# A change to a kernel

A Trainium2 kernel in raw Bass. Each change is traced through the code before it is run; then its result is given, and at the end why.

## The inputs

The reference program's inputs, by name, type and shape:

~~~text
x: float32 [50000, 96]
src: int32 [50000]
dst: int32 [50000]
edge_attr_32: float32 [50000, 32]
L0_gnn_W: float32 [96, 96]
L0_gnn_b: float32 [96]
L1_gnn_W1_msg: float32 [96, 96]
L1_gnn_W1_edge: float32 [32, 96]
L1_gnn_W1_root: float32 [96, 96]
L1_gnn_b1: float32 [96]
L1_gnn_W2_msg: float32 [96, 96]
L1_gnn_W2_edge: float32 [32, 96]
L1_gnn_W2_root: float32 [96, 96]
L1_gnn_b2: float32 [96]
L2_gnn_W: float32 [96, 96]
L2_gnn_b: float32 [96]
L3_gnn_W: float32 [96, 96]
L3_gnn_att_src: float32 [96]
L3_gnn_att_dst: float32 [96]
L3_gnn_bias: float32 [96]
~~~

## The kernel

This version passes the check below. Parts that the changes do not touch are left out, as marked.

~~~python
import numpy as np
import concourse.bass as bass
from concourse import mybir
from contextlib import ExitStack
F32 = mybir.dt.float32
I32 = mybir.dt.int32
F16 = mybir.dt.float16
ALU = mybir.AluOpType
ACT = mybir.ActivationFunctionType
D = 96
DE = 32
Q = 8
# ... lines 13 to 15 left out
LATE = 43
K = 391
KP = K + K % 2
NP = 128 * K
EP = NP
NCH = (K + Q - 1) // Q
FIX = K
TR = EP + 128
YW = D + 2
# ... lines 25 to 44 left out
def tiles(c):
    return min(Q, K - c * Q) if c < NCH else 1
def cols(c):
    first = c * Q if c < NCH else FIX
    return slice(first, first + tiles(c))
def rows(table, c):
    if c < NCH:
        return table[0:EP, :].rearrange("(p k) d -> p k d", p=128)[:, cols(c), :]
    return table[EP:TR, :].rearrange("(p k) d -> p k d", k=1)
STARTS = [b * Q for b in range(NCH - 1)] + [NCH * Q - 8, NCH * Q - 4, NCH * Q - 2, K, K + 1]
NL = len(STARTS) - 2
def width(c):
    return STARTS[c + 1] - STARTS[c]
def span(c):
    return slice(STARTS[c], STARTS[c + 1])
# ... lines 60 to 65 left out
def place(G, c):
    slot, first = STARTS[c] // Q % G.shape[1], STARTS[c] % Q
# ... lines 68 to 71 left out
    def __init__(self, k, name, slots, first=0):
        self.first = first
# ... lines 74 to 85 left out
def select_head(dve, k, F, tile, w):
    dve.tensor_scalar(F[:, 0, 0:w], F[:, 0, 0:w], k.head_early[:, 0:1], None, ALU.mult)
    dve.drain()
    for c in range(NCH - 1, NL):
        for q in range(width(c)):
            at = STARTS[c] + q
# ... lines 92 to 100 left out
    for first, last in zip(firsts, lasts):
# ... lines 102 to 133 left out
def segment_kernel(nc, x, src_k, dst_ext, dst_before, starts, edge_k, W0, b0, W1m, W1e, W1r, b1, W2m, W2e, W2r, b2,
                   Wg, bg, Wa, att, ba, out):
    ctx = ExitStack()
    with ctx:
        def sb(name, shape, dt=F32):
            return ctx.enter_context(nc.sbuf_tensor(name, shape, dt))
        def sem(name):
            return ctx.enter_context(nc.semaphore(name))
        dram = lambda name, shape: nc.dram_tensor(name, shape, F32).ap()
        xs = dram("xs", (NP, YW))
        t1, r1 = dram("t1", (TR, D)), dram("r1", (TR, D))
        t2, r2 = dram("t2", (TR, D)), dram("r2", (TR, D))
        t3 = dram("t3", (TR, 2 * D))
        t4 = dram("t4", (TR, D + 2))
        h0, h1, h2, h3 = (dram(f"h{i}", (128 * LATE_COL, w)) for i, w in enumerate((YW, D, 2 * D, YW)))
        h1b = dram("h1b", (128 * LATE_COL, D))
        xraw = dram("xraw", (128 * RAW * Q, D))
        k = Kept()
        k.sem = sem
        first, second, third, fourth, fifth = (ctx.enter_context(Stage(nc)) for _ in range(5))
        k.ident = sb("ident", [128, 128])
        k.before = sb("before", [128, 128])
        k.iota_lo = sb("iota_lo", [128, KP], F16)
        k.iota_hi = sb("iota_hi", [128, 128], F16)
        k.pid = sb("pid", [128, 1])
        k.pid_k = sb("pid_k", [128, 1])
        k.eps = sb("eps", [128, 1])
        k.msg_eps = sb("msg_eps", [128, 1])
        k.src = sb("src", [128, K], I32)
        k.nidx = sb("nidx", [128, K + 1], I32)
        k.dstf = sb("dstf", [128, K])
        k.next_same = sb("next_same", [128, K])
        k.dead = sb("dead", [128, K])
        k.lastok = sb("lastok", [128, K])
        k.cont = sb("cont", [128, K])
        k.restart = sb("restart", [128, K])
        k.carry_from = sb("carry_from", [128, 128])
        k.carry_into = sb("carry_into", [128, 128])
        k.through = sb("through", [D, 128])
        k.has_dead = sb("has_dead", [128, 1])
        k.no_carry = sb("no_carry", [128, 1])
        k.hrow = sb("hrow", [128, 1], I32)
        k.head_early = sb("head_early", [128, 1])
        k.raw_factor = sb("raw_factor", [128, RAW * Q])
        k.dst_in = sem("dst_in")
# ... lines 179 to 185 stand in the diff
        second.close()
        layer1(nc, k, fourth, third, "b", t2, r2, h1b, edge_k, W2e, (t3,), None)
        k.own = sb("own", [128, K + 1, 2])
        third.close()
        layer2(nc, k, fifth, fourth, t3, h2, t4, Wg, bg, Wa, att, ba)
        fourth.close()
        layer3(nc, k, fifth, t4, h3, out)
def numbering(nc, k, stage, src_k, dst_ext, x, xraw):
    EXACT = 3
    ctx = ExitStack()
    with ctx:
        def sb(name, shape, dt=F32):
            return ctx.enter_context(nc.sbuf_tensor("nu_" + name, shape, dt))
        def ps(name):
            return ctx.enter_context(nc.psum_tensor("nu_" + name, [128, 512], F32))
        def sem(name):
            return stage.sem("nu_" + name)
        dcur = sb("dcur", [128, K], I32)
        dnext = sb("dnext", [128, K], I32)
        last = sb("last", [128, K])
        lasti = sb("lasti", [128, K], I32)
        upto = sb("upto", [128, K])
        lasts = sb("lasts", [128, K])
        offs = sb("offs", [128, 1])
        g = sb("g", [128, K])
        hi = sb("hi", [128, K])
        lo = sb("lo", [128, K])
        t = sb("t", [128, K])
        ti = sb("ti", [128, K], I32)
        amount = sb("amount", [128, 2, K], I32)
        moving = sb("moving", [128, K], I32)
        moved = sb("moved", [128, BITS, K], I32)
        from_lo = sb("from_lo", [128, K])
        hot_lo = sb("hot_lo", [128, 2, Q, KP], F16)
        hot_hi = sb("hot_hi", [128, 2, Q, 128], F16)
        half_all = sb("half_all", [128, 1])
        nid = sb("nid", [128, K])
        summed = sb("summed", [128, K])
# ... lines 224 to 228 left out
        psC, psU, psO = ps("psC"), ps("psU"), ps("psO")
# ... lines 230 to 249 left out
        block = ctx.enter_context(nc.Block())
# ... lines 251 to 299 left out
        def _(dve):
# ... lines 301 to 345 left out
            for c in range(NCH):
# ... lines 347 to 351 left out
                n = tiles(c)
                dve.tensor_tensor(hot_hi[:, c % 2, 0:n, :], k.iota_hi[:, :].unsqueeze(1).to_broadcast([128, n, 128]),
                                  hi[:, cols(c)].unsqueeze(2).to_broadcast([128, n, 128]), ALU.is_equal)\
# ... lines 355 to 360 left out
            dve.tensor_tensor_scan(summed[:, :], psC[:, 0:K], g[:, :], 0.0, ALU.add, ALU.max)
# ... lines 362 to 367 left out
            dve.tensor_copy(fp[:, :], psO[:, 1:2])
            dve.drain()
            dve.scalar_tensor_tensor(zero_nodes[:, :], summed[:, :], fp[:, 0:1], nid[:, :],
                                     ALU.add, ALU.add).then_inc(listed, 1)
            dve.wait_ge(windows, 16)
            for b in reversed(range(BITS)):
                step = 1 << b
                dve.copy_predicated(E[:, step:K][:, ::-1], moved[:, b, step:K][:, ::-1], E[:, 0:K - step][:, ::-1])
                dve.drain()
            dve.copy_predicated(E[:, :], lasti[:, :], k.dstf[:, :])
            dve.drain()
            dve.tensor_copy(k.nidx[:, 0:K], E[:, :])
            dve.tensor_copy(k.nidx[:, FIX:FIX + 1], k.dstf[:, 0:1])
        @block.scalar
        def _(act):
            act.wait_ge(consts, 7)
            act.wait_ge(keyed, 1)
            for c in range(NCH):
                if c >= 2:
                    act.wait_ge(tallied, c - 1)
                for q in range(EXACT, tiles(c)):
                    made = act.activation(hot_lo[:, c % 2, q, :], k.iota_lo[:, :], ACT.Sign,
                                          bias=from_lo[:, c * Q + q:c * Q + q + 1])
                made.then_inc(upto_ready, 1)
        @block.tensor
        def _(pe):
            pe.wait_ge(consts, 7)
            pe.wait_ge(totals, 1)
            pe.matmul(psO[:, 0:1], k.before[:, :], upto[:, K - 1:K], start=True, stop=True).then_inc(offsets, 1)
            for c in range(NCH):
                pe.wait_ge(hot_ready, c + 1)
                for q in range(EXACT):
                    pe.matmul(psC[:, 0:KP], hot_hi[:, c % 2, q, :], hot_lo[:, c % 2, q, :],
                              start=c + q == 0, stop=c == NCH - 1 and q == EXACT - 1)
                pe.wait_ge(upto_ready, c + 1)
                for q in range(EXACT, tiles(c)):
                    done = pe.matmul(psU[:, 0:KP], hot_hi[:, c % 2, q, :], hot_lo[:, c % 2, q, :],
                                     start=c == 0 and q == EXACT, stop=c == NCH - 1 and q == tiles(c) - 1)
# ... lines 406 to 412 stand in the diff
    YRING = 4
    HELD_BACK = 36
    TILES = RAW * Q
    GROUPS = TILES // HOT
    LOOKS = 3
    ctx = ExitStack()
    with ctx:
        def sb(name, shape, dt=F32):
            return ctx.enter_context(nc.sbuf_tensor("en_" + name, shape, dt))
        def ps(name, banks=1):
            return ctx.enter_context(nc.psum_tensor("en_" + name, [128, banks * 512], F32))
        def sem(name):
            return stage.sem("en_" + name)
        dprev = sb("dprev", [128, 1], I32)
        ends = sb("ends", [128, 2, 128], I32)
        f = sb("f", [128, K + 1])
        s_hi = sb("s_hi", [128, K])
        s_from = sb("s_from", [128, K])
        hi = sb("hi", [128, K + 1])
        lo = sb("lo", [128, K + 1])
        t = sb("t", [128, K + 1])
        ti = sb("ti", [128, K + 1], I32)
        dcol = sb("dcol", [128, 1])
        late_dead = sb("late_dead", [128, 1])
        late_junk = sb("late_junk", [128, K - LATE_COL])
        pid_1 = sb("pid_1", [128, 1])
        after = sb("after", [128, 128])
# ... lines 440 to 446 stand in the diff
        picked = sb("picked", [128, LOOKS, KP], F16)
        table = sb("table", [128, 2, 2, KP], F16)
        low_bits = sb("low_bits", [128, K], I32)
        y = sb("y", [128, YRING, Q, YW])
        spare = k.O[:, HELD_BACK * Q:LATE * Q, :].rearrange("p a b -> p (a b)")
        turned_hi = k.O[:, LATE * Q:K, :].rearrange("p a b -> p (a b)")[:, 0:TILES * 64].bitcast(F16)
        halves = lambda at, n: spare[:, at // 2:(at + n) // 2].bitcast(F16)
        width = 2 * HOT * KP
        hots = lambda c: min(HOT, K - c * HOT) if c < NHOT else 1
        hot_at = lambda c: c * HOT if c < NHOT else FIX
        hot_s_lo = halves(0, width).rearrange("p (u q j) -> p u q j", u=2, q=HOT)
        hot_lo = halves(width, width).rearrange("p (u q j) -> p u q j", u=2, q=HOT)
        hot_s_hi, hot_hi, hot_hi_p = (
            halves(2 * width + i * 2 * HOT * 128, 2 * HOT * 128).rearrange("p (u q j) -> p u q j", u=2, q=HOT)
            for i in range(3))
# ... lines 462 to 468 stand in the diff
        s_signs = sem("s_signs")
        s_hot = sem("s_hot")
        s_tallied = sem("s_tallied")
        hot = sem("hot")
        weighted_p = sem("weighted_p")
        weighted_lo = sem("weighted_lo")
        tallied = sem("tallied")
        ident_ready = sem("ident_ready")
        src_turned = sem("src_turned")
        src_copied = sem("src_copied")
        tabled = sem("tabled")
        spread = sem("spread")
        looked = sem("looked")
        raw_rooted = sem("raw_rooted")
        floored = sem("floored")
        rooted = sem("rooted")
        placed_rows = sem("placed_rows")
        x_in = [sem(f"x_in{u}") for u in range(YRING)]
        scaled = sem("scaled")
# ... lines 488 to 500 stand in the diff
                    sp.wait_ge(x_out[u], 16 * (c // YRING))
                sp.dma_start(y[:, u, 0:tiles(c), 0:D], rows(x, c)).then_inc(x_in[u], 16)
            for c in range(YRING - 1):
                load(c)
            for c in range(NCH):
                sp.wait_ge(scaled, c + 1)
                sp.wait_ge(headed, c + 1)
                sp.dma_start(rows(xs, c), y[:, c % YRING, 0:tiles(c), :]).then_inc(x_out[c % YRING], 16)
                if c + YRING - 1 < NCH:
                    load(c + YRING - 1)
            for u in range(YRING):
                sp.wait_ge(x_out[u], 16 * rounds(NCH, u, YRING))
        @block.gpsimd
        def _(pool):
            pool.memset(after[:, :], 1.0).then_inc(consts, 1)
            pool.wait_ge(consts, 1)
            pool.affine_select(out=after[:, :], in_=after[:, :], compare_op=ALU.is_gt, fill=0.0,
                               base=0, pattern=[[-1, 128]], channel_multiplier=1).then_inc(consts, 1)
            for c in range(LATE):
                if c >= RING:
                    pool.wait_ge(placed[c % RING], 128 * (c // RING))
                if c == HELD_BACK:
                    pool.wait_ge(s_tallied, NHOT)
                    pool.wait_ge(tallied, NHOT + 1)
                for q in range(tiles(c)):
                    at = cols(c).start + q
                    pool.indirect_dma_start(k.O[:, at, :], None, x,
                                            bass.IndirectOffsetOnAxis(k.nidx[:, at:at + 1], 0))\
                        .then_inc(placed[c % RING], 16)
        @block.vector
        def _(dve):
            dve.tensor_copy(ident_16[:, :], k.ident[:, :]).then_inc(ident_ready, 1)
            dve.memset(table[:, :, :, :], 0.0)
            dve.tensor_copy(psI[:, 0:KP // 2], k.iota_lo[:, :].bitcast(F32))
            dve.tensor_copy(psI[:, KP // 2:KP // 2 + 64], k.iota_hi[:, :].bitcast(F32))
            dve.tensor_copy(f[:, 0:K], k.src[:, :])
            dve.drain()
            split(dve, f[:, 0:K], s_hi[:, :], lo[:, 0:K], t[:, 0:K], ti[:, 0:K])
# ... lines 539 to 545 stand in the diff
            dve.memset(k.cont[:, 0:1], 0.0)
            dve.drain()
            dve.tensor_copy(t[:, 1:K], k.cont[:, 1:K])
            dve.tensor_copy(t[:, 0:1], k.no_carry[:, :])
            dve.drain()
            dve.tensor_tensor_scan(f[:, 0:K], t[:, 0:K], t[:, 0:K], 1.0, ALU.mult, ALU.mult)
            dve.tensor_scalar(k.no_carry[:, :], k.no_carry[:, :], -1.0, BIG, ALU.add, ALU.mult)
            dve.drain()
            dve.tensor_scalar(t[:, 0:K], k.next_same[:, :], -1.0, 1.0, ALU.mult, ALU.add)
            dve.tensor_scalar(k.restart[:, :], k.cont[:, :], -1.0, BIG, ALU.add, ALU.mult)
            dve.drain()
            dve.tensor_tensor(k.dead[:, :], f[:, 0:K], t[:, 0:K], ALU.mult)
            dve.drain()
            dve.tensor_tensor(k.lastok[:, :], t[:, 0:K], k.dead[:, :], ALU.subtract)
            dve.scalar_tensor_tensor(hi[:, 0:K], k.dead[:, :], 1.0, k.iota_lo[:, 0:K], ALU.mult, ALU.mult,
                                     accum_out=dcol[:, :])
            dve.scalar_tensor_tensor(lo[:, 0:K], k.dead[:, :], 1.0, k.dead[:, :], ALU.mult, ALU.mult,
                                     accum_out=k.has_dead[:, :])
            dve.scalar_tensor_tensor(late_junk[:, :], k.dead[:, LATE_COL:K], 1.0, k.dead[:, LATE_COL:K],
                                     ALU.mult, ALU.mult, accum_out=late_dead[:, :])
            dve.tensor_scalar(row[:, :], k.dead[:, :], -1.0, 1.0, ALU.mult, ALU.add)
            dve.drain()
            dve.tensor_scalar(k.head_early[:, :], late_dead[:, :], -1.0, 1.0, ALU.mult, ALU.add)
            dve.drain()
            dve.tensor_tensor(dcol[:, :], dcol[:, :], k.head_early[:, :], ALU.mult)
            dve.tensor_scalar(pid_1[:, :], k.pid[:, :], 1.0, None, ALU.add)
            dve.tensor_copy(f[:, :], k.nidx[:, :])
            dve.drain()
            split(dve, f[:, :], hi[:, :], lo[:, :], t[:, :], ti[:, :])
            dve.drain()
            dve.scalar_tensor_tensor(hi[:, 0:K], hi[:, 0:K], 1.0, row[:, :], ALU.add, ALU.mult)
            dve.scalar_tensor_tensor(hi[:, FIX:FIX + 1], hi[:, FIX:FIX + 1], 1.0, k.has_dead[:, :],
                                     ALU.add, ALU.mult)
            dve.drain()
            dve.tensor_scalar(hi[:, :], hi[:, :], -1.0, None, ALU.add)
            dve.drain()
            for c in range(NHOT + 1):
                u, n = c % 2, hots(c)
                at = slice(hot_at(c), hot_at(c) + n)
                alike = lambda keys: (iota_hi.unsqueeze(1).to_broadcast([128, n, 128]),
                                      keys[:, at].unsqueeze(2).to_broadcast([128, n, 128]), ALU.is_equal)
# ... lines 587 to 594 left out
                    weight = float(c * HOT + q + 1) if c < NHOT else pid_1[:, 0:1]
                    made = dve.tensor_scalar(hot_lo[:, u, q, :], iota_lo, lo[:, at.start + q:at.start + q + 1],
                                             weight, ALU.is_equal, ALU.mult)
                made.then_inc(weighted_lo, 1)
            def write_table(i, values):
                dve.tensor_copy(ti[:, 0:K], values)
                dve.drain()
                dve.tensor_scalar(low_bits[:, :], ti[:, 0:K], 255, None, ALU.bitwise_and)
                dve.drain()
                dve.tensor_copy(table[:, i, 1, 0:K], low_bits[:, :])
                dve.tensor_tensor(table[:, i, 0, 0:K], values, low_bits[:, :], ALU.subtract).then_inc(tabled, 1)
            def look(n):
                i, tile = n // TILES, n % TILES
                dve.wait_ge(spread, n + 1)
                dve.scalar_tensor_tensor(picked[:, n % LOOKS, 0:K], k.iota_lo[:, 0:K], s_lo[:, tile:tile + 1], psL[n % 2][:, 0:K],
                                         ALU.is_equal, ALU.mult, accum_out=found[:, i, tile:tile + 1])\
                   .then_inc(looked, 1)
            dve.memset(y[:, :, :, COUNT:COUNT + 1], 1.0)
            dve.scalar_tensor_tensor(k.hrow[:, :], k.pid[:, :], float(LATE_COL), dcol[:, :], ALU.mult, ALU.add)
            dve.scalar_tensor_tensor(k.carry_from[:, :], ends[:, 0, :], k.dstf[:, K - 1:K], k.before[:, :],
                                     ALU.is_equal, ALU.mult)
            dve.scalar_tensor_tensor(k.carry_into[:, :], ends[:, 1, :], k.dstf[:, 0:1], after[:, :],
                                     ALU.is_equal, ALU.mult)
            dve.memset(shifted[:, 0:1], 0.0)
            dve.tensor_tensor(shifted[:, 1:128], ends[0:D, 1, 0:127], ends[0:D, 0, 1:128], ALU.is_equal)
            dve.tensor_tensor(k.through[:, :], ends[0:D, 0, :], ends[0:D, 1, :], ALU.is_equal)
            dve.drain()
            dve.tensor_tensor(k.through[:, :], k.through[:, :], shifted[:, :], ALU.mult)
            dve.drain()
            dve.tensor_scalar(k.through[:, :], k.through[:, :], -1.0, BIG, ALU.add, ALU.mult)
            dve.wait_ge(s_tallied, NHOT)
            dve.tensor_copy(t[:, 0:K], psS[:, 0:K])
            dve.drain()
            dve.tensor_tensor(inv_out[:, 1:K], t[:, 1:K], t[:, 0:K - 1], ALU.subtract)
            dve.tensor_tensor(inv_out[:, 0:1], t[:, 0:1], t[:, K - 1:K], ALU.add)
            dve.drain()
            dve.tensor_scalar(s_hi[:, :], inv_out[:, :], 0.5, 1.0, ALU.mult, ALU.max).then_inc(floored, 1)
            dve.drain()
# ... lines 633 to 639 stand in the diff
            dve.tensor_tensor(t[:, 0:K], t[:, 0:K], psA[:, 0:K], ALU.mult)
            dve.drain()
            dve.tensor_scalar(t[:, 0:K], t[:, 0:K], WHOLE, None, ALU.add)
            dve.drain()
            dve.tensor_scalar(t[:, 0:K], t[:, 0:K], -WHOLE, None, ALU.add)
            dve.drain()
            dve.tensor_scalar(t[:, 0:K], t[:, 0:K], float(K), -1.0, ALU.mult, ALU.add)
            dve.drain()
            dve.tensor_tensor(row[:, :], t[:, 0:K], psB[:, 0:K], ALU.add).then_inc(placed_rows, 1)
            dve.drain()
            write_table(1, row[:, :])
            for c in range(NCH):
                u, n = c % YRING, tiles(c)
                dve.wait_ge(x_in[u], 16 * (c // YRING + 1))
                dve.tensor_tensor(y[:, u, 0:n, 0:D], y[:, u, 0:n, 0:D],
                                  factor[:, cols(c)].unsqueeze(2).to_broadcast([128, n, D]),
                                  ALU.mult).then_inc(scaled, 1)
# ... lines 657 to 666 stand in the diff
        @block.scalar
        def _(act):
            act.wait_ge(keyed, 1)
            for c in range(NHOT + 1):
                u, n = c % 2, hots(c)
                if c < NHOT:
                    if c >= 2:
                        act.wait_ge(s_tallied, c - 1)
                    for q in range(n):
                        made = act.activation(hot_s_lo[:, u, q, :], k.iota_lo[:, :], ACT.Sign,
                                              bias=s_from[:, c * HOT + q:c * HOT + q + 1])
                    made.then_inc(s_signs, 1)
                act.wait_ge(hot, c + 1)
                act.activation(hot_hi_p[:, u, 0:n, :], hot_hi[:, u, 0:n, :], ACT.Copy,
                               scale=k.pid[:, :] if c < NHOT else 128.0).then_inc(weighted_p, 1)
                if c < GROUPS:
                    act.wait_ge(src_turned, c + 1)
                    act.activation(turned_hi[:, c * HOT * 128:(c + 1) * HOT * 128], psT[:, :], ACT.Copy)\
                       .then_inc(src_copied, 1)
            act.wait_ge(floored, 1)
            act.activation(inv_out[:, :], s_hi[:, :], ACT.Sqrt).then_inc(rooted, 1)
            act.wait_ge(placed_rows, 1)
            for c in range(NCH):
                u = c % YRING
                if c >= YRING:
                    act.wait_ge(x_out[u], 16 * (c // YRING))
                act.activation(y[:, u, 0:tiles(c), ROW], row[:, cols(c)], ACT.Copy).then_inc(headed, 1)
                if c == TILES // LOOKS + 4:
                    act.wait_ge(looked, TILES)
                    act.activation(found[:, 0, :], found[:, 0, :], ACT.Sqrt).then_inc(raw_rooted, 1)
        @block.tensor
        def _(pe):
            for c in range(NHOT + 1):
                u, n = c % 2, hots(c)
                first, final = c == 0, c == NHOT
                if c < NHOT:
                    pe.wait_ge(s_hot, c + 1)
                    if c < GROUPS:
# ... lines 705 to 724 left out
                done.then_inc(tallied, 1)
            pe.wait_ge(src_copied, GROUPS)
            for i in range(2 * TILES):
                if i % TILES == 0:
                    pe.wait_ge(tabled, i // TILES + 1)
                if i >= 2:
                    pe.wait_ge(looked, i - 1)
                tile = i % TILES
                for part in range(2):
                    done = pe.matmul(psL[i % 2][:, 0:KP], turned_hi[:, tile * 128:(tile + 1) * 128],
                                     table[:, i // TILES, part, :], start=part == 0, stop=part == 1)
                done.then_inc(spread, 1)
def layer0(nc, k, stage, old, x, xraw, xs, hist, t1, r1, W0, b0, Wm, Wr, b):
    SLOTS = 4
    HALF = Q // 2
    ctx = ExitStack()
    with ctx:
        def sb(name, shape, dt=F32):
            return ctx.enter_context(nc.sbuf_tensor("l0_" + name, shape, dt))
        def ps(name, banks):
            return ctx.enter_context(nc.psum_tensor("l0_" + name, [128, banks * 512], F32))
        def sem(name):
            return stage.sem("l0_" + name)
        w0 = sb("w0", [D, D])
        b0r = sb("b0r", [128, D])
        no_head = sb("no_head", [128, 1])
        w = sb("w", [D + 1, 2 * D])
        G = sb("G", [128, SLOTS, Q, YW])
        F = sb("F", [128, 1, YW])
        inv = sb("inv", [128, 4, Q])
        st = sb("st", [128, Q, 6])
        mv = sb("mv", [128, 2, Q, 2])
        rstd = sb("rstd", [128, 2, Q])
        shift = sb("shift", [128, 2, Q])
        sT = sb("sT", [D, 2, Q * 128])
        xT = sb("xT", [D + 1, 2, Q * 128])
        tr_out = sb("tr_out", [128, 2, Q, 2 * D])
        psS, psX, psN, psP = ps("psS", 1), ps("psX", 1), ps("psN", 2), ps("psP", 4)
        N = psN[:, :].rearrange("p (q d) -> p q d", q=Q)
        P = psP[:, :].rearrange("p (b d) -> p b d", b=4)
        sums = psN[:, 512:512 + ROW]
        weights = sem("weights")
        gathered = Landed(k, "l0", SLOTS, RAW)
        raw_in = [sem(f"raw_in{s}") for s in range(SLOTS)]
        placed = [k.sem(f"l0_placed{c}") for c in range(LATE, NCH + 1)]
        kept = [sem(f"kept{s}") for s in range(SLOTS)]
        headed = k.sem("l0_headed")
        ready = sem("ready")
        chained = sem("chained")
        carried = sem("carried")
        counted = sem("counted")
        turned_s = sem("turned_s")
        copied_s = sem("copied_s")
        mixed = sem("mixed")
        joined = sem("joined")
        measured = sem("measured")
        rooted = sem("rooted")
        factored = sem("factored")
        normed = sem("normed")
        turned_x = sem("turned_x")
        copied_x = sem("copied_x")
        multiplied = sem("multiplied")
        taken = sem("taken")
        stored = [sem(f"stored{u}") for u in range(2)]
        tile = lambda c: place(G, c) if c < NL else F[:, :, :]
        parts = lambda c: [range(a, min(a + HALF, width(c))) for a in range(0, width(c), HALF)]
        LAST = NL + 2
        block = ctx.enter_context(nc.Block())
        @block.sync
        def _(sp):
            clear(sp, old.sems)
            sp.dma_start(w0[:, :], W0).then_inc(weights, 16)
            sp.dma_start(w[0:D, 0:D], Wm).then_inc(weights, 16)
            sp.dma_start(w[0:D, D:2 * D], Wr).then_inc(weights, 16)
            sp.dma_start(w[D:D + 1, D:2 * D], b).then_inc(weights, 16)
            sp.dma_start(b0r[:, :], b0.to_broadcast([128, D])).then_inc(weights, 16)
            raw_rows = xraw.rearrange("(p c q) d -> p c q d", p=128, q=Q)
            def load_raw(c):
                s = c % SLOTS
                if c >= SLOTS:
                    sp.wait_ge(turned_s, fours(c - SLOTS + 1))
# ... lines 806 to 813 left out
                    load_raw(t + 2)
                if t < NCH - 1:
                    sp.wait_ge(chained, t + 1)
                    sp.dma_start(sums_of(hist, t), tile(t)).then_inc(kept[t % SLOTS], 16)
                c = t - 2
                if c >= 0:
                    u, n = c % 2, width(c)
                    sp.wait_ge(taken, c + 1)
                    sp.dma_start(part_of(t1, c), tr_out[:, u, 0:n, 0:D]).then_inc(stored[u], 16)
                    sp.dma_start(part_of(r1, c), tr_out[:, u, 0:n, D:2 * D]).then_inc(stored[u], 16)
            for u in range(2):
                sp.wait_ge(stored[u], 32 * rounds(NL + 1, u, 2))
        @block.gpsimd
        def _(pool):
            for c in range(LATE, NCH + 1):
                for q in range(tiles(c)):
                    at = cols(c).start + q
                    pool.indirect_dma_start(k.O[:, at, :], None, x,
                                            bass.IndirectOffsetOnAxis(k.nidx[:, at:at + 1], 0))\
                        .then_inc(placed[c - LATE], 16)
            for c in range(RAW, NL):
                s = c % SLOTS
                if SLOTS <= c < NCH:
                    pool.wait_ge(turned_s, fours(c - SLOTS + 1))
                    pool.wait_ge(counted, c - SLOTS + 1)
                    pool.wait_ge(chained, c - SLOTS + 2)
                    pool.wait_ge(kept[s], 16 * (c // SLOTS))
                for q in range(width(c)):
                    at = STARTS[c] + q
                    pool.indirect_dma_start(tile(c)[:, q, :], None, xs,
                                            bass.IndirectOffsetOnAxis(k.src[:, at:at + 1], 0))\
                        .then_inc(gathered.of(c), 16)
            for s in range(SLOTS):
                pool.wait_ge(kept[s], 16 * kept_before(s, SLOTS))
            pool.indirect_dma_start(F[:, 0, :], None, hist, bass.IndirectOffsetOnAxis(k.hrow[:, 0:1], 0))\
                .then_inc(headed, 16)
        @block.vector
        def _(dve):
            dve.memset(w[D:D + 1, 0:D], 0.0)
            dve.memset(xT[D:D + 1, :, :], 1.0).then_inc(ready, 1)
            dve.wait_ge(weights, 80)
            def chain(c):
                S = tile(c)
                if c < RAW:
                    dve.wait_ge(raw_in[c % SLOTS], 16 * (c // SLOTS + 1))
                    dve.memset(S[:, :, COUNT:YW], 1.0)
                    dve.tensor_tensor(S[:, :, 0:D], S[:, :, 0:D],
                                      k.raw_factor[:, span(c)].unsqueeze(2).to_broadcast([128, Q, D]), ALU.mult)
                else:
                    dve.wait_ge(gathered.of(c), gathered.by(c))
                    dve.tensor_copy(k.src[:, span(c)], S[:, :, ROW])
                dve.drain()
                for q in range(width(c)):
                    at = STARTS[c] + q
                    if at:
                        before = S[:, q - 1, 0:ROW] if q else tile(c - 1)[:, width(c - 1) - 1, 0:ROW]
                        done = dve.scalar_tensor_tensor(S[:, q, 0:ROW], before, k.cont[:, at:at + 1],
                                                        S[:, q, 0:ROW], ALU.mult, ALU.add)
                        if q < width(c) - 1:
                            dve.drain()
                done.then_inc(chained, 1)
            def close():
                dve.wait_ge(headed, 16)
                select_head(dve, k, F, tile, ROW)
                dve.wait_ge(carried, 1)
                dve.tensor_tensor(F[:, 0, 0:ROW], F[:, 0, 0:ROW], sums, ALU.add).then_inc(chained, 1)
# ... lines 880 to 889 stand in the diff
                if c < NL:
                    dve.tensor_tensor(v, v, k.lastok[:, span(c)], ALU.mult)
                    dve.drain()
                dve.wait_ge(mixed, c + 1)
                for q in range(n):
                    at = STARTS[c] + q
                    last = dve.scalar_tensor_tensor(k.O[:, at, :], N[:, q, 0:D], inv[:, c % 4, q:q + 1],
                                                    k.O[:, at, :], ALU.mult, ALU.add)
                last.then_inc(joined, 1)
                dve.drain()
                norm_stats(dve, lambda q: k.O[:, STARTS[c] + q, :], n, st, mv, u, measured)
            def factors(c):
                u, n = c % 2, width(c)
                dve.wait_ge(rooted, c + 1)
                dve.reciprocal(rstd[:, u, 0:n], rstd[:, u, 0:n])
                dve.drain()
                norm_shift(dve, mv, rstd, shift, u, n, factored)
            for t in range(LAST + 1):
                if t < NCH:
                    chain(t)
                if 1 <= t < NL + 2:
                    join(t - 1)
                    factors(t - 1)
                if t == NCH - 1:
                    for c in range(NCH, NL):
                        chain(c)
                if t == NCH:
                    close()
            dve.tensor_scalar(no_head[:, :], k.has_dead[:, :], -float(FAR), float(FAR), ALU.mult, ALU.add)
            dve.scalar_tensor_tensor(k.nidx[:, 0:K], k.dead[:, :], float(FAR), k.nidx[:, 0:K], ALU.mult, ALU.add)
            dve.drain()
            dve.tensor_tensor(k.nidx[:, FIX:FIX + 1], no_head[:, :], k.nidx[:, FIX:FIX + 1], ALU.add)
        @block.scalar
        def _(act):
            def count(c):
                act.wait_ge(chained, c + 1)
                if c >= 4:
                    act.wait_ge(joined, c - 3)
# ... lines 928 to 932 left out
            def apply(c):
                act.wait_ge(factored, c + 1)
                own = lambda q: k.O[:, STARTS[c] + q, :]
# ... lines 936 to 971 left out
        def _(pe):
# ... lines 973 to 982 left out
            def turn_x(c, i):
                pe.wait_ge(normed, c + 1)
                turn_half(c, i, psX, lambda q: k.O[:, STARTS[c] + q, :], copied_x, turned_x)
# ... lines 986 to 1014 left out
def layer1(nc, k, stage, old, name, table, root_rows, hist, edge_k, We, to, node):
    first = name == "a"
# ... lines 1017 to 1019 left out
    with ctx:
        def sb(tag, shape, dt=F32):
            return ctx.enter_context(nc.sbuf_tensor(f"l1{name}_{tag}", shape, dt))
        def ps(tag, banks):
            return ctx.enter_context(nc.psum_tensor(f"l1{name}_{tag}", [128, banks * 512], F32))
        def sem(tag):
            return stage.sem(f"l1{name}_{tag}")
# ... lines 1027 to 1033 left out
        if first:
# ... lines 1035 to 1038 left out
            psT, psP = ps("psT", 2), ps("psP", 4)
            P = psP[:, :].rearrange("p (q d) -> p q d", q=Q)
# ... lines 1041 to 1074 left out
        V = lambda c: E[STARTS[c] // Q % WAYS][:, STARTS[c] % Q:STARTS[c] % Q + width(c), 0:D]
        LAST = NL + 1
        block = ctx.enter_context(nc.Block())
        @block.sync
        def _(sp):
# ... lines 1080 to 1104 left out
            def keep(h):
                sp.wait_ge(chained, h + 1)
                sp.dma_start(sums_of(hist, h), tile(h)).then_inc(kept[STARTS[h] // Q % SLOTS], 16)
# ... lines 1108 to 1122 left out
        def _(pool):
            for c in range(NL):
# ... lines 1125 to 1129 left out
                for q in range(width(c)):
                    at = STARTS[c] + q
# ... lines 1132 to 1139 left out
        def _(dve):
# ... lines 1141 to 1144 left out
            def chain(c):
# ... lines 1146 to 1157 left out
                for q in range(width(c)):
                    at = STARTS[c] + q
# ... lines 1160 to 1178 left out
            def join(c):
# ... lines 1180 to 1183 left out
                if c < NL:
                    for q in range(n):
                        at = STARTS[c] + q
# ... lines 1187 to 1195 left out
                else:
                    dve.scalar_tensor_tensor(leaked[:, 0:n, :], r, LEAK, r, ALU.mult, ALU.max).then_inc(joined, 1)
                    dve.drain()
                    dve.tensor_tensor(k.O[:, span(c), :], k.O[:, span(c), :], leaked[:, 0:n, :], ALU.add)
                    dve.drain()
                    norm_stats(dve, lambda q: k.O[:, STARTS[c] + q, :], n, st, mv, c % 2, measured)
# ... lines 1202 to 1229 left out
        def _(act):
# ... lines 1231 to 1251 left out
            def apply(c):
                u, n = c % 2, width(c)
                act.wait_ge(factored, c + 1)
                own = lambda q: k.O[:, STARTS[c] + q, :]
# ... lines 1256 to 1259 left out
                act.activation(m[:, 0:n, :], k.O[:, span(c), :], ACT.Relu).then_inc(relued, 1)
# ... lines 1261 to 1274 left out
        def _(pe):
            pe.wait_ge(weights, 64 if first else 16)
            pe.wait_ge(ready, 1)
            def edges(c):
# ... lines 1279 to 1285 left out
                for a in range(0, width(c), 4):
                    n, at = min(4, width(c) - a), STARTS[c] % Q + a
# ... lines 1288 to 1290 left out
                    pe.wait_ge(edge_in[at // 4], 16 * (STARTS[c] // Q + 1))
# ... lines 1292 to 1323 left out
def layer2(nc, k, stage, old, table, hist, t4, Wg, bg, Wa, att, ba):
# ... lines 1325 to 1327 left out
    with ctx:
        def sb(name, shape, dt=F32):
            return ctx.enter_context(nc.sbuf_tensor("l2_" + name, shape, dt))
        def ps(name, banks):
            return ctx.enter_context(nc.psum_tensor("l2_" + name, [128, banks * 512], F32))
        def sem(name):
            return stage.sem("l2_" + name)
# ... lines 1335 to 1350 left out
        psT, psX, psN, psP = ps("psT", 2), ps("psX", 2), ps("psN", 2), ps("psP", 2)
# ... lines 1352 to 1354 left out
        P0 = psP[:, 0:PACK * W4].rearrange("p (q d) -> p q d", q=PACK)
        P1 = psP[:, 512:512 + (Q - PACK) * W4].rearrange("p (q d) -> p q d", q=Q - PACK)
# ... lines 1357 to 1386 left out
        LATE = 0
        LAST = NL + LATE + 6
        block = ctx.enter_context(nc.Block())
        @block.sync
        def _(sp):
# ... lines 1392 to 1398 left out
            for t in range(LAST + 1):
# ... lines 1400 to 1402 left out
                for c in due(t - 6, LATE):
# ... lines 1404 to 1409 left out
        def _(pool):
            for c in range(NL):
# ... lines 1412 to 1415 left out
                for q in range(width(c)):
                    at = STARTS[c] + q
# ... lines 1418 to 1425 left out
        def _(dve):
# ... lines 1427 to 1433 left out
            def chain(c):
# ... lines 1435 to 1437 left out
                for q in range(width(c)):
                    at = STARTS[c] + q
# ... lines 1440 to 1452 left out
            def join(c):
# ... lines 1454 to 1458 left out
                if c < NL:
                    for q in range(n):
                        at = STARTS[c] + q
                        last = dve.scalar_tensor_tensor(inv[:, u, q, :], inv[:, u, q, :], k.lastok[:, at:at + 1],
                                                        k.O[:, at, :], ALU.mult, ALU.add)
                else:
                    last = dve.tensor_tensor(v, v, k.O[:, span(c), :], ALU.add)
                last.then_inc(joined, 1)
            def measure(c):
                u, n = c % 2, width(c)
                dve.wait_ge(mixed, c + 1)
                dve.tensor_tensor(k.O[:, span(c), :], k.O[:, span(c), :], N[:, 0:n, 0:D], ALU.add).then_inc(added, 1)
                dve.drain()
                norm_stats(dve, lambda q: k.O[:, STARTS[c] + q, :], n, st, mv, u, measured)
# ... lines 1473 to 1478 left out
            for t in range(LAST + 1):
                for c in due(t - 4, LATE):
                    factors(c)
                for c in due(t - 3, LATE):
# ... lines 1483 to 1485 left out
                for c in due(t - 1, LATE):
# ... lines 1487 to 1489 left out
                for c in due(t - 6, LATE):
                    take_own(c)
        @block.scalar
        def _(act):
# ... lines 1494 to 1513 left out
            def apply(c):
                act.wait_ge(factored, c + 1)
                own = lambda q: k.O[:, STARTS[c] + q, :]
# ... lines 1517 to 1533 left out
            for t in range(LAST + 1):
                for c in due(t - 2, LATE):
                    copy_v(c)
                for c in due(t - 6, LATE):
                    take(c)
                for c in due(t - 5, LATE):
                    copy_x(c)
                for c in due(t - 4, LATE):
                    apply(c)
                for c in due(t - 3, LATE):
                    root(c)
                for c in due(t, LATE):
                    invert(c)
        @block.tensor
        def _(pe):
# ... lines 1549 to 1566 left out
            def turn_x(c):
# ... lines 1568 to 1570 left out
                turn(pe, psX, lambda q: k.O[:, STARTS[c] + q, :], width(c), k.ident).then_inc(turned_x, 1)
# ... lines 1572 to 1580 left out
            for t in range(LAST + 1):
                for c in due(t - 2, LATE):
                    mix(c)
                for c in due(t - 5, LATE):
                    multiply(c)
                for c in due(t - 4, LATE):
                    turn_x(c)
                for c in due(t - 1, LATE):
# ... lines 1589 to 1593 left out
def layer3(nc, k, stage, t4, hist, out):
# ... lines 1595 to 1598 left out
    with ctx:
        def sb(name, shape, dt=F32):
            return ctx.enter_context(nc.sbuf_tensor("l3_" + name, shape, dt))
        def ps(name):
            return ctx.enter_context(nc.psum_tensor("l3_" + name, [128, 512], F32))
        def sem(name):
            return stage.sem("l3_" + name)
# ... lines 1606 to 1663 left out
        block = ctx.enter_context(nc.Block())
        @block.sync
        def _(sp):
            for t in range(NL + 2):
# ... lines 1668 to 1672 left out
                if 0 <= c < NCH - 1:
                    sp.wait_ge(chained, c + 1)
                    sp.dma_start(sums_of(hist, c), tile(c)).then_inc(kept[STARTS[c] // Q % SLOTS], 16)
        @block.gpsimd
        def _(pool):
            def gather(c):
# ... lines 1679 to 1683 left out
                for q in range(width(c)):
                    at = STARTS[c] + q
# ... lines 1686 to 1693 left out
            def scatter(c):
                u = c % 2
                pool.wait_ge(normed, c + 1)
                for q in range(width(c)):
                    at = STARTS[c] + q
                    pool.indirect_dma_start(out, bass.IndirectOffsetOnAxis(k.nidx[:, at:at + 1], 0),
                                            k.O[:, at, :], None, bounds_check=NP - 1,
# ... lines 1701 to 1711 left out
        def _(dve):
# ... lines 1713 to 1728 left out
            def score(c):
                u, at, n = c % 2, STARTS[c], width(c)
# ... lines 1731 to 1792 left out
            def weigh(c):
# ... lines 1794 to 1801 left out
                dve.tensor_tensor(share[:, u, :, 0:n], ex[:, u, 2:4, 0:n],
                                  total[:, 0:n].unsqueeze(1).to_broadcast([128, 2, n]), ALU.mult)\
# ... lines 1804 to 1811 left out
            def measure(c):
                u, n = c % 2, width(c)
                dve.wait_ge(tanhed, c + 1)
                dve.tensor_tensor(e_out[:, c % 3, 0:n, :], tanhs[:, 0:n, :], k.O[:, span(c), :], ALU.add)\
# ... lines 1816 to 1839 left out
        def _(act):
# ... lines 1841 to 1878 left out
            def apply(c):
                u, n = c % 2, width(c)
                act.wait_ge(factored, c + 1)
                norm_apply(act, lambda q: e_out[:, c % 3, q, :], lambda q: k.O[:, STARTS[c] + q, :], rstd, shift, u, n)\
# ... lines 1883 to 1906 left out
def kernel(**inputs):
# ... lines 1908 to 1930 left out
    args = [put("x_pad", x), put("src_k", src.reshape(128, K)), put("dst_ext", dst_ext),
            put("dst_before", dst_ext[0:EP:K].reshape(128, 1)), put("starts", starts), put("edge_k", by_tile(attr))]
# ... lines 1933 to 1938 left out
~~~

## The check

Each version is built for the chip and then run in the instruction-level simulator with its race detector on. The run must end, and the outputs must be finite and agree with the reference within bounds. A version can fail by a data race, a semaphore race, a deadlock, NaN or inf, wrong values, a read of memory that it has not written, or a refusal by the build. The simulator fills memory that was never written with NaN and refuses most reads of bytes that still belong to an earlier tile.

## Change 1, to the kernel above

~~~diff
--- before.py
+++ after.py
@@ -179,7 +179,7 @@
         k.src_in = sem("src_in")
         numbering(nc, k, first, src_k, dst_ext, x, xraw)
         k.O = sb("O", [128, K + 1, D])
-        entry(nc, k, first, x, dst_before, starts, xs, b0)
+        entry(nc, k, first, x, dst_before, starts, xs)
         layer0(nc, k, second, first, x, xraw, xs, h0, t1, r1, W0, b0, W1m, W1r, b1)
         first.close()
         layer1(nc, k, third, second, "a", t1, r1, h1, edge_k, W1e, (t2, r2), (W2m, W2r, b2))
@@ -406,7 +406,7 @@
                 done.then_inc(tallied, 1)
             pe.wait_ge(row_sums, 1)
             pe.matmul(psO[:, 1:2], k.before[:, :], summed[:, K - 1:K], start=True, stop=True).then_inc(row_offs, 1)
-def entry(nc, k, stage, x, dst_before, starts, xs, b0):
+def entry(nc, k, stage, x, dst_before, starts, xs):
     RING = 8
     HOT = 4
     NHOT = (K + HOT - 1) // HOT
@@ -440,7 +440,6 @@
         shifted = sb("shifted", [D, 128])
         row = sb("row", [128, K])
         inv_out = sb("inv_out", [128, K])
-        b0r = sb("b0r", [128, D])
         ident_16 = sb("ident_16", [128, 128], F16)
         s_lo = sb("s_lo", [128, TILES])
         found = sb("found", [128, 2, TILES])
@@ -462,7 +461,7 @@
         psS, psA, psB, psI, psC, psT = ps("psS"), ps("psA"), ps("psB"), ps("psI"), ps("psC"), ps("psT")
         psL = [ps("psL0"), ps("psL1")]
         iota_lo, iota_hi = psI[:, 0:KP // 2].bitcast(F16), psI[:, KP // 2:KP // 2 + 64].bitcast(F16)
-        factor, b0p = psC[:, 0:K], psC[:, K:K + D]
+        factor = psC[:, 0:K]
         loaded = sem("loaded")
         consts = sem("consts")
         keyed = sem("keyed")
@@ -488,13 +487,13 @@
         headed = sem("headed")
         x_out = [sem(f"x_out{u}") for u in range(YRING)]
         placed = [k.sem(f"en_placed{s}") for s in range(RING)]
+        k.early_placed = placed
         block = ctx.enter_context(nc.Block())
         @block.sync
         def _(sp):
             sp.dma_start(dprev[:, :], dst_before).then_inc(loaded, 16)
             sp.dma_start(ends[:, 0, :], starts[0:1, :].to_broadcast([128, 128])).then_inc(loaded, 16)
             sp.dma_start(ends[:, 1, :], starts[1:2, :].to_broadcast([128, 128])).then_inc(loaded, 16)
-            sp.dma_start(b0r[:, :], b0.to_broadcast([128, D])).then_inc(loaded, 16)
             def load(c):
                 u = c % YRING
                 if c >= YRING:
@@ -539,7 +538,7 @@
             dve.drain()
             dve.tensor_scalar(s_from[:, :], lo[:, 0:K], -1.0, 0.5, ALU.mult, ALU.add).then_inc(keyed, 1)
             dve.tensor_copy(s_lo[:, :], lo[:, 0:TILES])
-            dve.wait_ge(loaded, 64)
+            dve.wait_ge(loaded, 48)
             dve.wait_ge(consts, 2)
             dve.tensor_tensor(k.no_carry[:, :], k.dstf[:, 0:1], dprev[:, :], ALU.is_equal)
             dve.tensor_tensor(k.cont[:, 1:K], k.dstf[:, 1:K], k.dstf[:, 0:K - 1], ALU.is_equal)
@@ -633,7 +632,6 @@
             write_table(0, s_hi[:, :])
             dve.wait_ge(rooted, 1)
             dve.reciprocal(factor, inv_out[:, :])
-            dve.tensor_copy(b0p, b0r[:, :])
             dve.wait_ge(tallied, NHOT + 1)
             dve.reciprocal(t[:, 0:K], psB[:, 0:K])
             dve.drain()
@@ -657,10 +655,6 @@
                 dve.drain()
                 for i in range(c * LOOKS, min((c + 1) * LOOKS, 2 * TILES)):
                     look(i)
-                if c < LATE:
-                    dve.wait_ge(placed[c % RING], 128 * (c // RING) + 16 * tiles(c))
-                    dve.tensor_tensor(k.O[:, cols(c), :], k.O[:, cols(c), :],
-                                      b0p.unsqueeze(1).to_broadcast([128, tiles(c), D]), ALU.add)
             dve.wait_ge(raw_rooted, 1)
             dve.reciprocal(k.raw_factor[:, :], found[:, 0, :])
             dve.tensor_copy(k.src[:, 0:TILES], found[:, 1, :])
@@ -880,10 +874,16 @@
             def join(c):
                 u, n, v = c % 2, width(c), inv[:, c % 4, 0:width(c)]
                 block = STARTS[c] // Q if c < NL else NCH
-                if block >= LATE and (c == NL or STARTS[c] % Q == 0):
-                    dve.wait_ge(placed[block - LATE], 16 * tiles(block))
-                    dve.tensor_tensor(k.O[:, cols(block), :], k.O[:, cols(block), :],
-                                      b0r[:, :].unsqueeze(1).to_broadcast([128, tiles(block), D]), ALU.add)
+                if c == NL or STARTS[c] % Q == 0:
+                    if block < LATE:
+                        early = k.early_placed
+                        dve.wait_ge(early[block % len(early)], 128 * (block // len(early)) + 16 * tiles(block))
+                    else:
+                        dve.wait_ge(placed[block - LATE], 16 * tiles(block))
+                    for q in range(0, tiles(block), 2):
+                        a, n2 = cols(block).start + q, min(2, tiles(block) - q)
+                        dve.tensor_tensor(k.O[:, a:a + n2, :], k.O[:, a:a + n2, :],
+                                          b0r[:, :].unsqueeze(1).to_broadcast([128, n2, D]), ALU.add)
                 dve.wait_ge(counted, c + 1)
                 dve.reciprocal(v, v)
                 dve.drain()
~~~

### Trace

1. The diff, in order.
 - Call and signature of `entry`: `b0` is dropped from both.
 - `b0r` in `entry`: a [128, 96] SBUF buffer (384 bytes a partition) is removed.
 - `factor, b0p = ...` becomes `factor = psC[:, 0:K]`: columns 391 to 486 of the `psC` bank are no longer used.
 - `k.early_placed = placed`: publishes the eight semaphores `en_placed0..7`.
 - The `b0r` DMA on `loaded` goes, and `dve.wait_ge(loaded, 64)` becomes 48.
 - `dve.tensor_copy(b0p, b0r[:, :])` is removed.
 - The per-block wait on `placed` and the add into `k.O` leave the loop in `entry`.
 - `join` in `layer0`: the add runs for every block, waits on `early` or on `placed`, and works two columns at a time.

2. Arguments and names. The call `entry(nc, k, first, x, dst_before, starts, xs)` has seven arguments for seven parameters. The printed uses of `b0` in `entry` were the DMA, the buffer and the copy, all removed. `layer0` still receives `b0` and loads its own `b0r` with `sp.dma_start(b0r[:, :], b0.to_broadcast([128, D])).then_inc(weights, 16)`. Closed.

3. Count on `loaded`. The remaining increments are `dprev`, `ends[:, 0, :]` and `ends[:, 1, :]`, 16 each, so 48 in all. The full total is needed, so no partial completion can meet it. The Trainium skill's DMA page warns that only the full count means that all the data has landed; 48 is the full count.

4. Can `layer0` read `b0r` before it lands? Its DVE has `dve.wait_ge(weights, 80)` before any `join`. Five DMAs of 16 each make 80, and `b0r` is the fifth. All adds come after that wait on the same queue.

5. Loop indices in `join`. K = 391, so NCH = 49. `STARTS` is 0, 8, ..., 376, then 384, 388, 390, 391, 392: 53 entries, so NL = 51.
 - c = 0: start 0, block 0, tiles 8, column pairs 0-1, 2-3, 4-5, 6-7.
 - c = 42: start 336, block 42, below LATE = 43, so the early branch.
 - c = 43: block 43, `placed[0]`, 128.
 - c = 48: start 384, block 48, tiles 7. Pairs start at 384, 386, 388 and 390, the last with `n2 = 1`. Wait on `placed[5]` for 112.
 - c = 49 and 50: starts 388 and 390 are not multiples of 8, so no second add.
 - c = 51 = NL: block 49, tiles 1, column 391, `placed[6]`, 16.
 Every column 0 to 391 gets the bias exactly once. `placed` in `layer0` has `range(43, 50)`, seven entries, so index 6 exists.

6. Values on the early semaphores. `pool` issues blocks 0 to 42, eight DMAs each, 16 per DMA, on `placed[c % RING]`: 128 per round. Block 0 waits in `join` for 0 + 128. Block 20 is slot 4, round 2, so 256 + 128 = 384. Block 42 is slot 2, round 5, so 640 + 128 = 768, and slot 2 carries blocks 2, 10, 18, 26, 34, 42: 6 × 128 = 768. `len(early)` is RING = 8. No value is unreachable.

7. Can increments of a later round meet an earlier wait? `if c >= RING: pool.wait_ge(placed[c % RING], 128 * (c // RING))` holds round r back until rounds below r have landed in full. A value of 128 × (r + 1) therefore needs all of round r. A `join` that arrives late finds a larger value, which is a legitimate pass.

8. Are those semaphores alive and uncleared in `layer0`? They are made by `k.sem(...)`, and `k.sem = sem` is the kernel-wide maker entered on the outer context. `clear(sp, old.sems)` concerns the sems of the stage object `first`; `stage.sem` makes the others, not these. `clear` and `Stage` have bodies left out, but the names tie the clear to the stage's own list. Late `l0_placed` semaphores are made in the same way.

9. The removed waits had a second effect: DVE formerly held `entry` open until the 43 blocks had landed. Now DVE has not itself waited for their DMAs when `layer0` begins. Which bytes do they touch? `pool.indirect_dma_start(k.O[:, at, :], None, x, ... k.nidx[:, at:at + 1] ...)` writes `k.O` and reads `x` and `k.nidx`. `k.O` is created in the outer context after `numbering`, and `k.nidx` at the top; neither is freed with `entry`. The buffers of `layer0` that take the freed space are not targets.

10. Does anything rewrite `k.nidx` under an in-flight DMA? The writes in `layer0` stand after the loop over `t`: `k.nidx[:, 0:K]`, then FIX. By then `join` has run for c = 0 to 51 (`1 <= t < NL + 2`, so t - 1 reaches 51) and waited for every early and late block. Ordered.

11. Does anything in `layer0` touch `k.O` before the wait? The printed accesses are `join`, `norm_stats`, `apply` and `turn_x`. `apply` follows `factored`, `turn_x` follows `normed`; both descend from `join(c)`. The bodies at 936 to 971 are partly left out, yet `own` is defined behind `act.wait_ge(factored, c + 1)`. The late DMAs write columns 344 and up, the early ones 0 to 343: disjoint.

12. Overlay in `entry`: `spare` is columns 288 to 343 of `k.O`, `turned_hi` columns 344 and up. At block 36 `pool` waits for `s_tallied` NHOT and `tallied` NHOT + 1 before writing 288 and later. Those waits stay. The region of `turned_hi` is written only by the late DMAs of `layer0`.

13. Same-engine hazards on DVE. The pair adds write disjoint columns. The next reader of `k.O` is the `scalar_tensor_tensor` with `mixed`; between stand `dve.reciprocal(v, v)` and `dve.drain()`. For c = 51 the drain after the reciprocal still stands. For c = 49 and 50 the add is several drains back. Operands are SBUF fp32, all starting at partition 0, shapes [128, n2, 96] on both sides. Legal on VectorE.

14. Removed instructions in the `entry` loop. Was the add a spacer that separated `look` results from a reader? The loop keeps `dve.drain()` before its looks. `found[:, 1, :]` is read after the loop by `dve.tensor_copy(k.src[:, 0:TILES], ...)`. With three looks per trip, 49 trips offer 147 looks. RAW is in a line left out, but from trip LATE = 43 on the passing code already had no add there, so only a final look before trip 43 could have had one after it, and such a look has the drains of later trips behind it. Removed `b0p` copy: neighbours `reciprocal(factor, ...)` and `wait_ge(tallied, NHOT + 1)`; `factor` is first read many drains later. Closed.

15. Deadlock. `pool` in `entry` waits only on itself, `s_tallied` and `tallied`; PE reaches those without the removed DVE waits. `join` waits for DMAs already queued in program order before any `layer0` work of `pool`. No cycle.

16. Weighing. No fault was met. The riskiest new access is the add on `k.O` for early blocks, across the stage boundary; `dve.wait_ge(early[block % len(early)], 128 * (block // len(early)) + 16 * tiles(block))`, with the round gate in `pool`, orders it. The bias arithmetic is the same as before, one add per element ahead of the mix. The forecast is a pass, with the unseen bodies of `clear` and `Stage` as the remaining doubt.

Verdict before the run: it passes the check (chance of passing: 90 in 100).

### Result

The version passed the check. It also gave the right result on a Trainium2 chip.

## Why change 1 passed

A near version failed with a data race:

~~~text
PsumBankConflict: PSUM bank conflict (core 0): PE WRITE(l0_psP) and the earlier DVE READ(l0_psP) both use PSUM bank 4, partitions 0-31, and nothing orders them: the earlier instruction is DVE instruction #1173 and engine PE is only synchronized with DVE instructions through #1172.
Prior Instruction I-8661 : DVE TensorTensor wait:S[en_placed1]>=128 out=[dt.float32@O_set+768:[[37632, 128], [1, 768]]] in=[dt.float32@O_set+768:[[37632, 128], [1, 768]], dt.float32@l0_psP_set+384:[[2048, 128], [0, 8], [1, 96]]] op=AluOpType.add 
[cut]
~~~

From that version to this one:

~~~diff
--- before.py
+++ after.py
@@ -758,5 +758,4 @@
         P = psP[:, :].rearrange("p (b d) -> p b d", b=4)
         sums = psN[:, 512:512 + ROW]
-        b0p = psP[:, 4 * D:5 * D]
         weights = sem("weights")
         gathered = Landed(k, "l0", SLOTS, RAW)
@@ -848,5 +847,4 @@
             dve.memset(xT[D:D + 1, :, :], 1.0).then_inc(ready, 1)
             dve.wait_ge(weights, 80)
-            dve.tensor_copy(b0p, b0r[:, :])
             def chain(c):
                 S = tile(c)
@@ -883,6 +881,8 @@
                     else:
                         dve.wait_ge(placed[block - LATE], 16 * tiles(block))
-                    dve.tensor_tensor(k.O[:, cols(block), :], k.O[:, cols(block), :],
-                                      b0p.unsqueeze(1).to_broadcast([128, tiles(block), D]), ALU.add)
+                    for q in range(0, tiles(block), 2):
+                        a, n2 = cols(block).start + q, min(2, tiles(block) - q)
+                        dve.tensor_tensor(k.O[:, a:a + n2, :], k.O[:, a:a + n2, :],
+                                          b0r[:, :].unsqueeze(1).to_broadcast([128, n2, D]), ALU.add)
                 dve.wait_ge(counted, c + 1)
                 dve.reciprocal(v, v)
~~~

The easiest place to break was the moved bias add in `join`, which now runs while PE works on other `layer0` blocks. This version reads the bias from SBUF: `b0r[:, :].unsqueeze(1).to_broadcast([128, n2, D])`, loaded before `dve.wait_ge(weights, 80)` passes. The add touches no PSUM bank.

The near version read `b0p = psP[:, 4 * D:5 * D]`, columns 384 to 479 of the first bank of `psP`. Banks 0 to 3 go to `psS`, `psX` and `psN`, so that is PSUM bank 4, the one in the message. The blamed read is DVE #1173, the add for block 1 (`O_set+768` is column 8, `S[en_placed1]>=128`). PE was synchronized only through #1172, and the add carries no `then_inc`, so nothing held the PE write back. Disjoint columns do not help: the Trainium skill's PSUM page says to guard by bank and quadrant.

The old kernel kept its `b0p` in `psC` inside `entry`, where no printed line has PE write that bank, and its late adds in `layer0` already read `b0r`.

The early gathers are covered by `dve.wait_ge(early[block % len(early)], 128 * (block // len(early)) + 16 * tiles(block))`, with the round gate in `pool`. The cut into pairs of columns is not what removes the PSUM read.

The trace in hindsight. The forecast was right. Steps 5 to 7 and 11 decided it: every column gets one add behind a reachable wait. Step 13, "Operands are SBUF fp32", is the fact that excludes the near version's bank conflict, though the trace never raised that risk.

Step 12 is false in "is written only by the late DMAs of `layer0`": `act.activation(turned_hi[...], psT[:, :], ACT.Copy)` in `entry` also writes it, and `join` later writes those columns too.

Step 15 is too wide in "already queued in program order before any `layer0` work of `pool`": that holds for blocks below 43 only, while the late DMAs that `join` also waits for are the first work of `pool` in `layer0`, with no wait printed before them.

Steps 8 and 11 rested partly on left-out lines (`clear`, `Stage`, 936 to 971); step 14 names the left-out `RAW`, but its argument does not need the value. The clean run settles the doubt over `clear` for this program.

To carry over. When an operation moves to a stage where PE runs beside it, check each operand's PSUM bank, not only its columns, against PE's writes, and whether any increment that PE waits for follows that read. A constant kept in SBUF avoids the question.
